# A change to a kernel

A Trainium2 kernel in raw Bass. Each change is traced through the code before it is run; then its result is given, and at the end why.

## The inputs

From the reference program:

~~~python
kernel_name = 'mk_adaln_ffn_d2_seqx_r8_6b408c'
~~~

The reference program's inputs, by name, type and shape:

~~~text
x: float32 [8, 256, 128]
cond_1024: float32 [8, 128]
L0_cond_weight: float32 [128, 128]
L0_ffn_Wqkv: float32 [6, 128, 3072]
L0_ffn_q_scale: float32 [6, 64]
L0_ffn_k_scale: float32 [6, 64]
L0_ffn_Wo: float32 [6, 1024, 128]
L0_ffn_ln_g: float32 [6, 128]
L0_ffn_ln_b: float32 [6, 128]
L0_ffn_W1: float32 [6, 128, 682]
L0_ffn_b1: float32 [6, 682]
L0_ffn_W2: float32 [6, 341, 128]
L0_ffn_b2: float32 [6, 128]
L1_cond_weight: float32 [256, 256]
L1_cond_bias: float32 [256]
L1_ffn_weight: float32 [128, 128]
L1_ffn_bias: float32 [128]
~~~

## The kernel

This version passes the check below. Parts that the changes do not touch are left out, as marked.

~~~python
from contextlib import ExitStack
import numpy as np
import concourse.bass as bass
from concourse import mybir
ALU = mybir.AluOpType
ACT = mybir.ActivationFunctionType
AX = mybir.AxisListType
F32 = mybir.dt.float32
BF16 = mybir.dt.bfloat16
I32 = mybir.dt.int32
P = 128
B, T, D = 8, 256, 128
L = 6
HEADS, DH = 16, 64
INNER = HEADS * DH
W = 32
FF = 341
FB = [(0, 128), (128, 128), (256, 85)]
NG, GB = 2, 4
CH, NC = 64, 4
UT = GB * CH
HP = HEADS // 2
CREDIT = 2
# ... lines 24 to 26 left out
def rope_tables():
    half = np.arange(0, DH, 2, dtype=np.float32)
# ... lines 29 to 34 left out
    scale = (base[None, :] ** power[:, None]).astype(np.float32)
    scale = np.concatenate([scale, scale], -1)
# ... lines 37 to 41 left out
    return np.ascontiguousarray(np.tile(tabs, (GB, 1, 1, 1))).astype(np.float32)
def window_masks():
    i, j = np.arange(W)[:, None], np.arange(2 * W)[None, :]
    inside = (j >= i) & (j <= i + W)
    usual = np.where(inside, 0.0, NEG)
    first = np.where(inside & (j >= W), 0.0, NEG)
    return np.ascontiguousarray(np.tile(np.stack([first, usual], 1), (GB, 1, 1))).astype(np.float32)
def build(nc, xT, condT, w_cond, wqkv, scales, wo, w1, w2, smalls, w_cell, b_cell, w_out, b_out,
          tables, masks, ident, outT):
    with ExitStack() as ctx:
        def sb(name, shape, dt=F32):
            return ctx.enter_context(nc.sbuf_tensor(name, shape, dt))
        def sem(name):
# ... lines 55 to 60 stand in the diff
        edge = sb("edge", [P, NC + 1, B])
        xs = sb("xs", [P, 2, GB, W])
        xs1 = sb("xs1", [P, GB, CH])
        wqkv_s = sb("wqkv_s", [P, 3 * INNER])
        wo_s = sb("wo_s", [P, 8, D])
        w1_s = sb("w1_s", [P, 2 * FF])
        w2_s = sb("w2_s", [P, 3, D])
        small_s = sb("small_s", [P, 9])
# ... lines 69 to 74 left out
        id_b = sb("id_b", [P, P], BF16)
        mean_w = sb("mean_w", [P, P])
        consts = sb("consts", [P, 4])
        warm = sb("warm", [P, 2])
        sq = sb("sq", [P, 2, 1024])
        rot = sb("rot", [P, 2, 1024])
        rot2 = sb("rot2", [P, 2, 1024])
# ... lines 82 to 85 left out
        rn = sb("rn", [P, 4, HEADS])
        qT = sb("qT", [P, 2, HP, GB, W])
        kT = [sb(f"kT{g}", [P, 3, HP, GB, W]) for g in range(NG)]
        v = [sb(f"v{g}", [P, 3, INNER]) for g in range(NG)]
        mx = sb("mx", [P, 2, HEADS])
        sm = sb("sm", [P, 2, HEADS])
        rs = sb("rs", [P, 2, HEADS])
        prob = sb("prob", [P, 2, HEADS, 2 * W])
        probT = sb("probT", [P, 2, 2, HP, 2, W])
        oT = sb("oT", [P, GB, 2, 4, 2, W])
        xc = sb("xc", [P, UT])
        xcs = sb("xcs", [P, UT])
        lv = sb("lv", [P, UT])
        rv = sb("rv", [P, UT])
        xn = sb("xn", [P, UT])
        xg = sb("xg", [P, UT])
        gl = sb("gl", [P, 3, UT])
        hh = sb("hh", [P, 3, UT])
# ... lines 104 to 127 left out
        names = ("xs_ready edge_kept table_ready "
# ... lines 129 to 132 left out
                 "add_K0 add_Q0 add_K1 add_Q1 scaled_K0 scaled_Q0 scaled_K1 scaled_Q1 "
                 "cp_K0 cp_Q0 cp_K1 cp_Q1 cp_V0 cp_V1 "
                 "mm_S0 mm_S1 max0 max1 sub0 sub1 exp0 exp1 sum0 sum1 rec0 rec1 prob0 prob1 probT0 probT1 "
                 "mm_O oT_ready mm_Y x1_ready xs1_body xs1_ready mm_mean xc_ready xcs_ready mm_var lv_ready "
# ... lines 137 to 143 stand in the diff
        loaded = sem("loaded")
        dve_at = sem("dve_at")
        pe_at = sem("pe_at")
        act_at = sem("act_at")
        pool_at = sem("pool_at")
        inp_ready = sem("inp_ready")
# ... lines 150 to 163 left out
        def unit(l, c, g):
            return l * (NC * NG) + c * NG + g
        def after(n):
            return n + 1 + CREDIT
        def group(buf, g, start):
            return buf[:, GB * g:GB * g + GB, bass.ds(start, CH)]
        def by_seq(ap):
# ... lines 171 to 186 stand in the diff
            for dst, src in ((x0[:], xT), (cnd[:, 0, :], condT), (wc_s[:], w_cond), (base_tab[:], tables),
                             (mask_f[:], masks), (id_f[:], ident),
                             (cellx[:], w_cell[0:P, :]), (cellh[:], w_cell[P:2 * P, :]),
                             (cellb[:], b_cell), (bo_s[:], b_out),
# ... lines 191 to 220 stand in the diff
                sp.dma_start(outT[:, bass.ds(k * (CH * B), CH * B)], fin[:]).then_inc(stored, 16)
            sp.wait_ge(stored, 16 * (NC + 1))
        @block.gpsimd
        def _(pool):
# ... lines 225 to 235 left out
            pool.memset(consts[:, 2:3], 1e-8).then_inc(ready, 1)
            for n in names:
                pool.sem_inc(s[n], CREDIT)
            for g in range(NG):
# ... lines 240 to 266 stand in the diff
            pe.matmul(att[:, 0, 0:B], wc2[:], cnd[:, 2, :], start=True, stop=True).then_inc(pe_at, 1)
            pe.wait_ge(dve_at, 12)
            for b in range(B):
                mm = pe.matmul(pair[:, b // 4, 256 * (b % 4):256 * (b % 4) + 256], wc_s[:], xm[:, b, :],
                               start=(b % 2 == 0), stop=True, skip_group_check=True)
            mm.then_inc(pe_at, 1)
            def project(name, w, col, par, n, waits):
                for q, val in waits:
                    pe.wait_ge(q, val)
                for half in range(2):
                    mm = pe.matmul(pair[:, par, 512 * half:512 * half + 512],
                                   xs[:, w].rearrange("p b i -> p (b i)"),
                                   wqkv_s[:, col + 512 * half:col + 512 * half + 512], start=True, stop=True)
                mm.then_inc(s["mm_" + name], 1)
            def turn(t, par, n, waits):
                pe.wait_ge(s["scaled_" + kq[t]], after(n))
                for q, val in waits:
                    pe.wait_ge(q, val)
                for hp in range(HP):
# ... lines 286 to 371 stand in the diff
                            pe.wait_ge(k_kept[g], 16 * (m + 1))
                        else:
                            pe.wait_ge(s["cp_K1"], after(n))
                            pe.wait_ge(s["cp_Q1"], after(n))
                        for r in range(2):
                            pe.matmul(att[:, 2 * w + r, :], id_b[:],
# ... lines 378 to 394 stand in the diff
            with pe.Fori(0, NC) as k:
                for blk in range(2):
                    pe.wait_ge(gate_ready, k * CH + TB * blk + 1)
                    for half in range(2):
# ... lines 399 to 402 left out
                        mm = pe.matmul(out, cellx[:, D * half:D * half + D],
                                       x[:, :, bass.ds(1 + k * CH + TB * blk, TB)].rearrange("p b t -> p t b"),
                                       start=False, stop=False, skip_group_check=True)
                    for t in range(TB * blk, TB * blk + TB):
# ... lines 407 to 409 left out
                        for half in range(2):
                            col = 16 * (t % TB) + 8 * half
                            mm = pe.matmul(att[:, blk, col:col + B], cellh[:, D * half:D * half + D],
# ... lines 413 to 415 left out
                for j in range(4):
                    mm = pe.transpose(pair[:, 0, P * j:P * j + P],
# ... lines 418 to 420 left out
                for j in range(4):
                    mm = pe.transpose(pair[:, 1, P * j:P * j + P],
                                      qz[:, 4 * j:4 * j + 4, :].rearrange("p k j -> p (k j)"), id_f[:])
                mm.then_inc(xd_tr, 1)
                pe.wait_ge(xd_ready, k + 1)
# ... lines 426 to 431 stand in the diff
            act.activation(cnd[:, 3, :], att[:, 0, 0:B], ACT.Ln, bias=consts[:, 2:3]).then_inc(act_at, 1)
            act.wait_ge(act_at, 2)
            act.activation(cnd[:, 4, :], cnd[:, 3, :], ACT.Exp, scale=-0.5).then_inc(act_at, 1)
            def squares(t, n):
                act.wait_ge(s["mm_" + kq[t]], after(n))
                act.wait_ge(s["ss_" + kq[t - 2]], n + CREDIT if t < 2 else after(n))
                act.activation(sq[:, t % 2, :], pair[:, PAIR_OF[t], :], ACT.Square).then_inc(s["sq_" + kq[t]], 1)
            def norms(t, n):
                act.wait_ge(s["ssc_" + kq[t]], after(n))
                act.activation(lg[:, t, :], ss[:, t, :], ACT.Ln, scale=float(2 ** 20)).then_inc(s["ln_" + kq[t]], 1)
                act.wait_ge(s["ln_" + kq[t]], after(n))
# ... lines 443 to 500 stand in the diff
                for t in range(CH):
                    act.wait_ge(cell_mm, k * CH + t + 1)
                    act.activation(gates[:, t % 2, :], att[:, t // TB, 16 * (t % TB):16 * (t % TB) + 16],
                                   ACT.Tanh).then_inc(gate_ready, 1)
        @block.vector
        def _(dve):
            def same(out, in_):
                return dve.tensor_scalar(out, in_, 1.0, None, ALU.mult)
# ... lines 509 to 557 left out
            def layer_start(l):
                dve.wait_ge(s_w["scales"], 16 * (l + 1))
                for k in range(2):
                    ins = dve.tensor_tensor(
                        tab[:, 2 * k:2 * k + 2].rearrange("p k w d -> p (k w) d"),
                        base_tab[:, 2 * k:2 * k + 2].rearrange("p k w d -> p (k w) d"),
                        sc_s[:, k, :].unsqueeze(1).broadcast_to([P, 2 * (T // W), DH]), ALU.mult)
                ins.then_inc(s["table_ready"], 1)
                dve.wait_ge(s["table_ready"], l + 1 + CREDIT)
            def rope(t, n, c):
                w, kind, buf = t // 2, 2 * (1 - t % 2), t % 2
                src = kv_order(pair[:, PAIR_OF[t], :])
                dve.wait_ge(s["sq_" + kq[t]], after(n))
                dve.wait_ge(s["tr_" + kq[t - 2]], n + CREDIT if t < 2 else after(n))
                def table(j):
                    return tab[:, j, bass.ds(2 * c + w, 1), :].broadcast_to([P, HEADS, DH])
                dve.tensor_tensor(kv_order(rot[:, buf, :]), src, table(kind), ALU.mult)
                dve.tensor_tensor(rot2[:, buf, :].rearrange("p (h q x) -> p h q x", q=2, x=DH // 2)[:, :, ::-1, :],
                                  src.rearrange("p h (q x) -> p h q x", q=2),
                                  table(kind + 1).rearrange("p h (q x) -> p h q x", q=2),
                                  ALU.mult).then_inc(s["rope_" + kq[t]], 1)
                dve.tensor_reduce(ss[:, t, :], kv_order(sq[:, buf, :]), AX.X, ALU.add).then_inc(s["ss_" + kq[t]], 1)
                dve.wait_ge(s["ss_" + kq[t]], after(n))
                dve.tensor_scalar(ss[:, t, :], ss[:, t, :], 1e-24, None, ALU.max).then_inc(s["ssc_" + kq[t]], 1)
            def newton(t, n):
                dve.wait_ge(s["ex_" + kq[t]], after(n))
                dve.tensor_tensor(rr[:, t, :], r0[:, t, :], r0[:, t, :], ALU.mult).then_inc(s["n1_" + kq[t]], 1)
                dve.wait_ge(s["n1_" + kq[t]], after(n))
                dve.scalar_tensor_tensor(rr[:, t, :], rr[:, t, :], -0.5, ss[:, t, :], ALU.mult,
                                         ALU.mult).then_inc(s["n2_" + kq[t]], 1)
# ... lines 588 to 593 stand in the diff
                    tn = unit(tl, tc, tg)
# ... lines 595 to 675 stand in the diff
            link(dve.tensor_scalar(cellh[:, 0:D], cellh[:, 0:D], 0.5, None, ALU.mult))
            link(dve.tensor_scalar(cellb[:, 0:D], cellb[:, 0:D], 1.0, 0.5, ALU.add, ALU.mult))
            assert chain[0] == CELL_AT, chain
# ... lines 679 to 683 left out
            with dve.Fori(0, NC) as k:
# ... lines 685 to 699 left out
                dve.tensor_copy(hist[:, 0, :], hist[:, CH, :]).then_inc(hist_kept, 1)
                dve.wait_ge(hist_kept, k + 2)
                dve.wait_ge(out_mm, k + 1)
                dve.wait_ge(stored, 16 * (k + 1))
                dve.scalar_tensor_tensor(fin[:].rearrange("p (t b) -> p t b", b=B),
                                         pair[:, 1, 512:1024].rearrange("p (t b) -> p t b", b=B), bo_s[:],
# ... lines 706 to 711 stand in the diff
           L0_ffn_ln_g, L0_ffn_ln_b, L0_ffn_W1, L0_ffn_b1, L0_ffn_W2, L0_ffn_b2, L1_cond_weight,
           L1_cond_bias, L1_ffn_weight, L1_ffn_bias):
    import concourse.bacc as bacc
# ... lines 715 to 717 left out
    wo = a["L0_ffn_Wo"].reshape(L, 4, 4, 2, 32, D).transpose(0, 2, 4, 1, 3, 5).reshape(L, P, 8 * D)
    w2 = np.zeros((L, P, 3, D), f)
    b1 = np.zeros((L, P, 6), f)
    for k, (f0, fn) in enumerate(FB):
        w2[:, 0:fn, k] = a["L0_ffn_W2"][:, f0:f0 + fn]
        for half in range(2):
            b1[:, 0:fn, 3 * half + k] = a["L0_ffn_b1"][:, FF * half + f0:FF * half + f0 + fn]
    smalls = np.concatenate([a["L0_ffn_ln_g"][:, :, None], a["L0_ffn_ln_b"][:, :, None], b1,
                             a["L0_ffn_b2"][:, :, None]], 2)
    ins = {
        "xT": a["x"].transpose(2, 0, 1), "condT": a["cond_1024"].T, "w_cond": a["L0_cond_weight"],
        "wqkv": a["L0_ffn_Wqkv"], "scales": np.stack([a["L0_ffn_q_scale"], a["L0_ffn_k_scale"]], 1),
        "wo": wo, "w1": a["L0_ffn_W1"], "w2": w2.reshape(L, P, 3 * D), "smalls": smalls,
        "w_cell": a["L1_cond_weight"], "b_cell": a["L1_cond_bias"][None, :], "w_out": a["L1_ffn_weight"],
        "b_out": a["L1_ffn_bias"][:, None], "tables": rope_tables(), "masks": window_masks(),
        "ident": np.eye(P, dtype=f),
    }
    nc = bacc.Bacc("TRN2", target_bir_lowering=False, num_devices=1)
# ... lines 736 to 740 left out
    build(nc, outT=outT, **aps)
    r = run_bass_kernel_spmd(nc, [arrays], core_ids=[0])
    return np.ascontiguousarray(r.results[0]["outT"].reshape(D, T, B).transpose(2, 1, 0))
~~~

## The check

Each version is built for the chip and then run in the instruction-level simulator with its race detector on. The run must end, and the outputs must be finite and agree with the reference within bounds. A version can fail by a data race, a semaphore race, a deadlock, NaN or inf, wrong values, a read of memory that it has not written, or a refusal by the build. The simulator fills memory that was never written with NaN and refuses most reads of bytes that still belong to an earlier tile.

## Change 1, to the kernel above

~~~diff
--- before.py
+++ after.py
@@ -55,6 +55,8 @@
             return ctx.enter_context(nc.semaphore(name))
         att = ctx.enter_context(nc.psum_tensor("att", [P, 4, 512], F32))
         pair = ctx.enter_context(nc.psum_tensor("pair", [P, 2, 1024], F32))
+        bank_y, bank_var, bank_mean = pair[:, 1, 0:UT], pair[:, 1, UT:2 * UT], pair[:, 1, 512:512 + UT]
+        bank_h = [pair[:, 1, 512:1024], pair[:, 0, 0:512], pair[:, 0, 512:1024]]
         x0 = sb("x0", [P, B, T])
         x = sb("x", [P, B, T + 1])
         x1 = sb("x1", [P, B, T + 1])
@@ -137,7 +139,7 @@
                  "rv_ready xn_ready xg_ready mm_H glu hid mm_Z x_ready").split()
         s = {n: sem(n) for n in names}
         kq = ["K0", "Q0", "K1", "Q1"]
-        s_w = {n: sem("load_" + n) for n in ("qkv", "rest", "scales")}
+        s_w = {n: sem("load_" + n) for n in ("V", "K", "Q", "rest", "scales")}
         k_kept = [sem(f"k_kept{g}") for g in range(NG)]
         v_kept = [sem(f"v_kept{g}") for g in range(NG)]
         ready = sem("ready")
@@ -171,16 +173,21 @@
             return ap.rearrange("p (b t) -> p b t", b=GB)
         def kv_order(ap):
             return ap.rearrange("p (h x) -> p h x", x=DH)
-        def walk(eng, layer_start, iteration, layer_end):
-            with eng.Fori(0, L) as l:
+        def walk(eng, layer_start, iteration):
+            layer_start(0)
+            iteration((0, 0, 0), None)
+            iteration((0, 0, 1), (0, 0, 0))
+            with eng.Fori(1, NC) as c:
+                iteration((0, c, 0), (0, c - 1, 1))
+                iteration((0, c, 1), (0, c, 0))
+            with eng.Fori(1, L) as l:
                 layer_start(l)
-                iteration((l, 0, 0), None)
-                with eng.Fori(0, NC - 1) as c:
+                iteration((l, 0, 0), (l - 1, NC - 1, 1))
+                iteration((l, 0, 1), (l, 0, 0))
+                with eng.Fori(1, NC) as c:
+                    iteration((l, c, 0), (l, c - 1, 1))
                     iteration((l, c, 1), (l, c, 0))
-                    iteration((l, c + 1, 0), (l, c, 1))
-                iteration((l, NC - 1, 1), (l, NC - 1, 0))
-                layer_end(l)
-                iteration(None, (l, NC - 1, 1))
+            iteration(None, (L - 1, NC - 1, 1))
         block = ctx.enter_context(nc.Block())
         @block.sync
         def _(sp):
@@ -191,30 +198,33 @@
                              (wq_s[:], w_out.rearrange("o (k j) -> o k j", k=4)),
                              (hist[:, 0, :], condT)):
                 sp.dma_start(dst, src).then_inc(loaded, 16)
-            def layer_start(l):
-                n = unit(l, 0, 0)
-                sp.wait_ge(s["mm_V1"], n + CREDIT)
-                sp.wait_ge(s["mm_Q1"], n + CREDIT)
-                sp.dma_start(wqkv_s[:], wqkv[bass.ds(l, 1)].rearrange("a p n -> p (a n)")).then_inc(s_w["qkv"], 16)
-                sp.wait_ge(s["table_ready"], l + CREDIT)
+            def load_part(l, k, name):
+                sp.dma_start(wqkv_s[:, INNER * k:INNER * (k + 1)],
+                             wqkv[bass.ds(l, 1), :, INNER * k:INNER * (k + 1)].rearrange("a p n -> p (a n)")
+                             ).then_inc(s_w[name], 16)
+            def load_scales(l):
                 sp.dma_start(sc_s[:], scales[bass.ds(l, 1)].rearrange("a k d -> a (k d)").partition_broadcast(P)
                              ).then_inc(s_w["scales"], 16)
+            def load_rest(l):
+                for dst, src in ((wo_s, wo), (w1_s, w1), (w2_s, w2), (small_s, smalls)):
+                    sp.dma_start(dst[:], src[bass.ds(l, 1)].rearrange("a p n -> p (a n)")).then_inc(s_w["rest"], 16)
+            load_part(0, 2, "V")
+            load_part(0, 1, "K")
+            load_part(0, 0, "Q")
+            load_scales(0)
+            load_rest(0)
+            with sp.Fori(1, L) as l:
+                n = unit(l, 0, 0)
+                sp.wait_ge(s["table_ready"], l + CREDIT)
+                load_scales(l)
+                sp.wait_ge(s["mm_V1"], n + CREDIT)
+                load_part(l, 2, "V")
+                sp.wait_ge(s["mm_K1"], n + CREDIT)
+                load_part(l, 1, "K")
+                sp.wait_ge(s["mm_Q1"], n + CREDIT)
+                load_part(l, 0, "Q")
                 sp.wait_ge(s["x_ready"], n + CREDIT)
-                sp.dma_start(wo_s[:], wo[bass.ds(l, 1)].rearrange("a p n -> p (a n)")).then_inc(s_w["rest"], 16)
-                sp.dma_start(w1_s[:], w1[bass.ds(l, 1)].rearrange("a p n -> p (a n)")).then_inc(s_w["rest"], 16)
-                sp.dma_start(w2_s[:], w2[bass.ds(l, 1)].rearrange("a p n -> p (a n)")).then_inc(s_w["rest"], 16)
-                sp.dma_start(small_s[:], smalls[bass.ds(l, 1)].rearrange("a p n -> p (a n)")
-                             ).then_inc(s_w["rest"], 16)
-            def iteration(head, tail):
-                if tail:
-                    g = tail[2]
-                    sp.wait_ge(s["mm_O"], after(unit(*tail)))
-                    sp.dma_start(v[g][:, 0, :], v[g][:, 2, :]).then_inc(v_kept[g], 16)
-                if head:
-                    g = head[2]
-                    sp.wait_ge(s["mm_S1"], after(unit(*head)))
-                    sp.dma_start(kT[g][:, 0], kT[g][:, 2]).then_inc(k_kept[g], 16)
-            walk(sp, layer_start, iteration, lambda l: None)
+                load_rest(l)
             sp.sem_inc(stored, 16)
             with sp.Fori(0, NC) as k:
                 sp.wait_ge(fin_ready, k + 1)
@@ -240,27 +250,25 @@
                 pool.sem_inc(k_kept[g], 16)
                 pool.sem_inc(v_kept[g], 16)
             def iteration(head, tail):
+                if tail:
+                    tn = unit(*tail)
+                    pool.wait_ge(s["rec1"], after(tn))
+                    pool.tensor_tensor(prob[:, 1], prob[:, 1],
+                                       rs[:, 1, :].unsqueeze(2).broadcast_to([P, HEADS, 2 * W]),
+                                       ALU.mult).then_inc(s["prob1"], 1)
                 if head:
                     n = unit(*head)
-                    for a, b in ((0, 1), (2, 3)):
-                        for t in (a, b):
-                            buf = t % 2
-                            pool.wait_ge(s["rope_" + kq[t]], after(n))
-                            pool.tensor_tensor(rot[:, buf, :], rot[:, buf, :], rot2[:, buf, :],
-                                               ALU.add).then_inc(s["add_" + kq[t]], 1)
-                        for t in (a, b):
-                            buf = t % 2
-                            pool.wait_ge(s["norm_" + kq[t]], after(n))
-                            pool.wait_ge(s["add_" + kq[t]], after(n))
-                            pool.tensor_tensor(kv_order(rot[:, buf, :]), kv_order(rot[:, buf, :]),
-                                               rn[:, t, :].unsqueeze(2).broadcast_to([P, HEADS, DH]),
-                                               ALU.mult).then_inc(s["scaled_" + kq[t]], 1)
-                    for w in range(2):
-                        pool.wait_ge(s[f"rec{w}"], after(n))
-                        pool.tensor_tensor(prob[:, w], prob[:, w],
-                                           rs[:, w, :].unsqueeze(2).broadcast_to([P, HEADS, 2 * W]),
-                                           ALU.mult).then_inc(s[f"prob{w}"], 1)
-            walk(pool, lambda l: None, iteration, lambda l: None)
+                    for t in range(4):
+                        buf = t % 2
+                        pool.wait_ge(s["rope_" + kq[t]], after(n))
+                        pool.tensor_tensor(rot[:, buf, :], rot[:, buf, :], rot2[:, buf, :],
+                                           ALU.add).then_inc(s["add_" + kq[t]], 1)
+                        pool.wait_ge(s["norm_" + kq[t]], after(n))
+                        pool.wait_ge(s["add_" + kq[t]], after(n))
+                        pool.tensor_tensor(kv_order(rot[:, buf, :]), kv_order(rot[:, buf, :]),
+                                           rn[:, t, :].unsqueeze(2).broadcast_to([P, HEADS, DH]),
+                                           ALU.mult).then_inc(s["scaled_" + kq[t]], 1)
+            walk(pool, lambda l: None, iteration)
         @block.tensor
         def _(pe):
             pe.wait_ge(dve_at, 4)
@@ -286,86 +294,44 @@
                     mm = pe.transpose(pair[:, par, 128 * hp:128 * hp + 128],
                                       rot[:, t % 2, 128 * hp:128 * hp + 128], id_f[:])
                 mm.then_inc(s["tr_" + kq[t]], 1)
-            def attention_out(n):
-                pe.wait_ge(s["probT1"], after(n))
-                pe.wait_ge(s["probT0"], after(n))
-                pe.wait_ge(s["cp_V1"], after(n))
-                pe.wait_ge(s["sub1"], after(n))
             def iteration(head, tail):
+                if tail:
+                    tl, tc, tg = tail
+                    tn = unit(tl, tc, tg)
                 if head:
                     l, c, g = head
                     n = unit(l, c, g)
                     m = l * NC + c
-                    pe.wait_ge(s["xs_ready"], after(n))
-                    pe.wait_ge(s_w["qkv"], 16 * (l + 1))
-                    project("K0", 0, INNER, 0, n, [(s["cp_K1"], n + CREDIT)])
-                    project("Q0", 0, 0, 1, n, [(s["cp_Q1"], n + CREDIT)])
-                if tail:
-                    tl, tc, tg = tail
-                    tn = unit(tl, tc, tg)
-                    tm = tl * NC + tc
-                    attention_out(tn)
-                    pe.wait_ge(v_kept[tg], 16 * (tm + 1))
-                    pe.matmul(att[:, 0, 0:2], id_b[:], id_b[:, 0:2], start=True, stop=True,
-                              skip_group_check=True)
-                    for w in range(2):
-                        for hp in range(HP):
-                            for r in range(2):
-                                q, row = hp // 2, 2 * (hp % 2) + r
-                                h = 2 * hp + r
-                                for half in range(2):
-                                    for b in range(GB):
-                                        mm = pe.matmul(
-                                            att[32 * row:32 * row + 32, b, 64 * (4 * w + q):64 * (4 * w + q) + 64],
-                                            probT[32 * b:32 * b + 32, w, r, hp, half, :],
-                                            v[tg][32 * b:32 * b + 32, w + half, DH * h:DH * h + DH],
-                                            start=(half == 0), stop=(half == 1), skip_group_check=True)
-                    mm.then_inc(s["mm_O"], 1)
-                if head:
-                    project("V0", 0, 2 * INNER, 0, n, [(s["rope_K0"], after(n))])
-                    turn(0, 1, n, [(s["rope_Q0"], after(n))])
-                    project("K1", 1, INNER, 0, n, [(s["cp_V0"], after(n))])
-                if tail:
-                    pe.wait_ge(s["oT_ready"], after(tn))
-                    pe.wait_ge(s_w["rest"], 64 * (tl + 1))
-                    for k in range(8):
-                        mm = pe.matmul(att[:, 0, 0:UT], wo_s[:, k, :],
-                                       oT[:, :, :, k // 2, k % 2, :].rearrange("p b w i -> p (b w) i"),
-                                       start=(k == 0), stop=(k == 7))
-                    mm.then_inc(s["mm_Y"], 1)
-                if head:
-                    turn(1, 1, n, [(s["cp_K0"], after(n))])
-                    project("Q1", 1, 0, 0, n, [(s["rope_K1"], after(n))])
-                if tail:
-                    pe.wait_ge(s["xs1_ready"], after(tn))
-                    pe.matmul(att[:, 1, 0:UT], mean_w[:], xs1[:].rearrange("p b t -> p (b t)"),
-                              start=True, stop=True).then_inc(s["mm_mean"], 1)
-                if head:
-                    project("V1", 1, 2 * INNER, 1, n, [(s["cp_Q0"], after(n))])
-                if tail:
-                    pe.wait_ge(s["xcs_ready"], after(tn))
-                    pe.matmul(att[:, 2, 0:UT], mean_w[:], xcs[:], start=True, stop=True).then_inc(s["mm_var"], 1)
-                if head:
-                    turn(2, 0, n, [(s["rope_Q1"], after(n))])
-                if tail:
-                    pe.wait_ge(s["xg_ready"], after(tn))
-                    for k, (f0, fn) in enumerate(FB):
-                        for half in (1, 0):
-                            mm = pe.matmul(att[0:fn, 1 + k, UT * half:UT * half + UT],
-                                           w1_s[:, FF * half + f0:FF * half + f0 + fn], xg[:],
-                                           start=(half == 1), stop=True, skip_group_check=True)
-                    mm.then_inc(s["mm_H"], 1)
-                if head:
-                    turn(3, 1, n, [(s["cp_V1"], after(n))])
-                if tail:
-                    pe.wait_ge(s["hid"], after(tn))
-                    for k, (f0, fn) in enumerate(FB):
-                        mm = pe.matmul(att[:, 0, 0:UT], w2_s[0:fn, k, :], hh[0:fn, k, :],
-                                       start=(k == 0), stop=(k == 2))
-                    mm.then_inc(s["mm_Z"], 1)
-                if head:
-                    for w in range(2):
-                        pe.wait_ge(s["x_ready"], n + CREDIT)
+                def attention_out(part):
+                    if not tail:
+                        return
+                    w, quarter = part // 4, part % 4
+                    if quarter == 0:
+                        pe.wait_ge(s[f"probT{w}"], after(tn))
+                        if w == 0:
+                            pe.wait_ge(s["cp_V1"], after(tn))
+                            pe.wait_ge(v_kept[tg], 16 * (tl * NC + tc + 1))
+                            pe.wait_ge(s["sub1"], after(tn))
+                        pe.matmul(att[:, 0, 256 * w:256 * w + 2], id_b[:], id_b[:, 0:2], start=True, stop=True,
+                                  skip_group_check=True)
+                    for hp in (2 * quarter, 2 * quarter + 1):
+                        for r in range(2):
+                            q, row = hp // 2, 2 * (hp % 2) + r
+                            h = 2 * hp + r
+                            for half in range(2):
+                                for b in range(GB):
+                                    mm = pe.matmul(
+                                        att[32 * row:32 * row + 32, b, 64 * (4 * w + q):64 * (4 * w + q) + 64],
+                                        probT[32 * b:32 * b + 32, w, r, hp, half, :],
+                                        v[tg][32 * b:32 * b + 32, w + half, DH * h:DH * h + DH],
+                                        start=(half == 0), stop=(half == 1), skip_group_check=True)
+                    if part == 7:
+                        mm.then_inc(s["mm_O"], 1)
+                def scores(w, hps):
+                    if not head:
+                        return
+                    if hps[0] == 0:
+                        pe.wait_ge(s["oT_ready"], n + CREDIT)
                         if w == 0:
                             pe.wait_ge(s["cp_K0"], after(n))
                             pe.wait_ge(s["cp_Q0"], after(n))
@@ -378,17 +344,83 @@
                                       (mask[:, bass.ds(c, 1)] if w == 0 else mask[:, NC - 1:NC]
                                        ).rearrange("p a h j -> p (a h j)"),
                                       start=True, stop=False, skip_group_check=True)
-                        for hp in range(HP):
-                            for b in range(GB):
-                                for r in range(2):
-                                    mm = pe.matmul(
-                                        att[32 * b:32 * b + 32, 2 * w + r, 64 * hp:64 * hp + 64],
-                                        qT[64 * r:64 * r + 64, w, hp, b, :],
-                                        kT[g][64 * r:64 * r + 64, w:w + 2, hp, b, :],
-                                        start=False, stop=True, skip_group_check=True)
+                    for hp in hps:
+                        for b in range(GB):
+                            for r in range(2):
+                                mm = pe.matmul(
+                                    att[32 * b:32 * b + 32, 2 * w + r, 64 * hp:64 * hp + 64],
+                                    qT[64 * r:64 * r + 64, w, hp, b, :],
+                                    kT[g][64 * r:64 * r + 64, w:w + 2, hp, b, :],
+                                    start=False, stop=True, skip_group_check=True)
+                    if hps[-1] == HP - 1:
                         mm.then_inc(s[f"mm_S{w}"], 1)
+                if head:
+                    pe.wait_ge(s["xs_ready"], after(n))
+                    pe.wait_ge(s_w["V"], 16 * (l + 1))
+                    project("V0", 0, 2 * INNER, 0, n, [(s["hid"], n - 1 + CREDIT), (s["cp_Q1"], n + CREDIT)])
+                    project("V1", 1, 2 * INNER, 1, n, [(s["x_ready"], n - 1 + CREDIT)])
+                    project("K0", 0, INNER, 0, n, [(s_w["K"], 16 * (l + 1)), (s["cp_V0"], after(n))])
+                attention_out(0)
+                if head:
+                    project("Q0", 0, 0, 1, n, [(s_w["Q"], 16 * (l + 1)), (s["cp_V1"], after(n))])
+                attention_out(1)
+                attention_out(2)
+                if head:
+                    project("K1", 1, INNER, 0, n, [(s["rope_K0"], after(n))])
+                    turn(0, 1, n, [(s["rope_Q0"], after(n))])
+                attention_out(3)
+                attention_out(4)
+                if head:
+                    turn(1, 1, n, [(s["cp_K0"], after(n))])
+                    project("Q1", 1, 0, 0, n, [(s["rope_K1"], after(n))])
+                attention_out(5)
+                attention_out(6)
+                attention_out(7)
+                if head:
+                    turn(2, 0, n, [(s["rope_Q1"], after(n))])
+                if tail:
+                    if head:
+                        pe.wait_ge(s["cp_Q0"], after(n))
+                    else:
+                        pe.wait_ge(s["x_ready"], tn + CREDIT)
+                    pe.wait_ge(s_w["rest"], 64 * (tl + 1))
+                    pe.wait_ge(s["oT_ready"], after(tn))
+                    for k in range(8):
+                        mm = pe.matmul(bank_y, wo_s[:, k, :],
+                                       oT[:, :, :, k // 2, k % 2, :].rearrange("p b w i -> p (b w) i"),
+                                       start=(k == 0), stop=(k == 7))
+                    mm.then_inc(s["mm_Y"], 1)
+                if head:
+                    turn(3, 0, n, [(s["cp_K1"], after(n))])
+                if tail:
+                    pe.wait_ge(s["xs1_ready"], after(tn))
+                    pe.matmul(bank_mean, mean_w[:], xs1[:].rearrange("p b t -> p (b t)"),
+                              start=True, stop=True).then_inc(s["mm_mean"], 1)
+                scores(0, range(0, HP // 2))
+                if tail:
+                    pe.wait_ge(s["xcs_ready"], after(tn))
+                    pe.matmul(bank_var, mean_w[:], xcs[:], start=True, stop=True,
+                              skip_group_check=True).then_inc(s["mm_var"], 1)
+                scores(0, range(HP // 2, HP))
+                if tail:
+                    if head:
+                        pe.wait_ge(s["cp_Q1"], after(n))
+                    pe.wait_ge(s["xg_ready"], after(tn))
+                    for k, (f0, fn) in enumerate(FB):
+                        for half in (1, 0):
+                            mm = pe.matmul(bank_h[k][0:fn, UT * half:UT * half + UT],
+                                           w1_s[:, FF * half + f0:FF * half + f0 + fn], xg[:],
+                                           start=(half == 1), stop=True, skip_group_check=True)
+                        mm.then_inc(s["mm_H"], 1)
+                scores(1, range(HP))
+                if tail:
+                    pe.wait_ge(s["hid"], after(tn))
+                    for k, (f0, fn) in enumerate(FB):
+                        mm = pe.matmul(bank_y, w2_s[0:fn, k, :], hh[0:fn, k, :],
+                                       start=(k == 0), stop=(k == 2), skip_group_check=True)
+                    mm.then_inc(s["mm_Z"], 1)
             pe.wait_ge(ready, 2)
-            walk(pe, lambda l: None, iteration, lambda l: None)
+            walk(pe, lambda l: None, iteration)
             pe.wait_ge(q_at, QSTEPS)
             pe.transpose(pair[:, 0, 0:P], qz[:, 0:4, :].rearrange("p k j -> p (k j)"), id_f[:]).then_inc(y_tr, 1)
             pe.wait_ge(dve_at, CELL_AT)
@@ -426,6 +458,10 @@
                 pe.matmul(pair[:, 1, 512:1024], wdT[:], xdT[:], start=True, stop=True).then_inc(out_mm, 1)
         @block.scalar
         def _(act):
+            def load_set(number):
+                act.add_instruction(mybir.InstLoadActFuncSet(name=nc.get_next_instruction_name(),
+                                                             act_func_set_id=number))
+            load_set(LN_EXP_SET)
             act.wait_ge(ready, 1)
             act.activation(warm[:, 1:2], warm[:, 0:1], ACT.Ln).then_inc(act_at, 1)
             act.wait_ge(pe_at, 1)
@@ -443,58 +479,63 @@
                 act.activation(r0[:, t, :], lg[:, t, :], ACT.Exp, bias=consts[:, 0:1],
                                scale=-0.5).then_inc(s["ex_" + kq[t]], 1)
             def iteration(head, tail):
+                if tail:
+                    tg, tn = tail[2], unit(*tail)
                 if head:
                     l, c, g = head
                     n = unit(l, c, g)
                     m = l * NC + c
+                    act.wait_ge(s["mm_V0"], after(n))
+                    act.activation(v[g][:, 1, :], pair[:, 0, :], ACT.Copy).then_inc(s["cp_V0"], 1)
+                    act.wait_ge(s["mm_V1"], after(n))
+                    act.wait_ge(v_kept[g], 16 * (m + 1))
+                    act.activation(v[g][:, 2, :], pair[:, 1, :], ACT.Copy).then_inc(s["cp_V1"], 1)
                     squares(0, n)
                     squares(1, n)
                     norms(0, n)
                     norms(1, n)
-                    act.wait_ge(s["mm_V0"], after(n))
-                    act.activation(v[g][:, 1, :], pair[:, 0, :], ACT.Copy).then_inc(s["cp_V0"], 1)
+                    squares(2, n)
                     act.wait_ge(s["tr_K0"], after(n))
                     act.activation(kT[g][:, 1].rearrange("p h b i -> p (h b i)"), pair[:, 1, :],
                                    ACT.Copy).then_inc(s["cp_K0"], 1)
-                    squares(2, n)
+                    norms(2, n)
                     act.wait_ge(s["tr_Q0"], after(n))
                     act.activation(qT[:, 0].rearrange("p h b i -> p (h b i)"), pair[:, 1, :],
                                    ACT.Copy).then_inc(s["cp_Q0"], 1)
                     squares(3, n)
-                    norms(2, n)
-                if tail:
-                    tn = unit(*tail)
-                    act.wait_ge(s["xc_ready"], after(tn))
-                    act.activation(xcs[:], xc[:], ACT.Square).then_inc(s["xcs_ready"], 1)
-                if head:
-                    act.wait_ge(s["mm_V1"], after(n))
-                    act.wait_ge(v_kept[g], 16 * (m + 1))
-                    act.activation(v[g][:, 2, :], pair[:, 1, :], ACT.Copy).then_inc(s["cp_V1"], 1)
                     norms(3, n)
                 if tail:
-                    act.wait_ge(s["mm_var"], after(tn))
-                    act.activation(lv[:], att[:, 2, 0:UT], ACT.Ln, bias=consts[:, 1:2]).then_inc(s["lv_ready"], 1)
-                    act.wait_ge(s["lv_ready"], after(tn))
-                    act.activation(rv[:], lv[:], ACT.Exp, scale=-0.5).then_inc(s["rv_ready"], 1)
+                    act.wait_ge(s["mm_O"], after(tn))
+                    act.dma_start(v[tg][:, 0, :], v[tg][:, 2, :]).then_inc(v_kept[tg], 16)
                 if head:
                     act.wait_ge(s["tr_K1"], after(n))
                     act.wait_ge(k_kept[g], 16 * (m + 1))
                     act.activation(kT[g][:, 2].rearrange("p h b i -> p (h b i)"), pair[:, 0, :],
                                    ACT.Copy).then_inc(s["cp_K1"], 1)
-                if tail:
-                    act.wait_ge(s["mm_H"], after(tn))
+                    act.wait_ge(s["tr_Q1"], after(n))
+                    act.activation(qT[:, 1].rearrange("p h b i -> p (h b i)"), pair[:, 0, :],
+                                   ACT.Copy).then_inc(s["cp_Q1"], 1)
+                if tail:
+                    act.wait_ge(s["xc_ready"], after(tn))
+                    act.activation(xcs[:], xc[:], ACT.Square).then_inc(s["xcs_ready"], 1)
+                    act.wait_ge(s["mm_var"], after(tn))
+                    act.activation(lv[:], bank_var, ACT.Ln, bias=consts[:, 1:2]).then_inc(s["lv_ready"], 1)
+                    act.wait_ge(s["lv_ready"], after(tn))
+                    act.activation(rv[:], lv[:], ACT.Exp, scale=-0.5).then_inc(s["rv_ready"], 1)
+                    load_set(GELU_SET)
                     for k, (f0, fn) in enumerate(FB):
-                        act.activation(gl[0:fn, k, :], att[0:fn, 1 + k, UT:2 * UT], ACT.Gelu,
+                        act.wait_ge(s["mm_H"], 3 * tn + k + 1 + CREDIT)
+                        act.activation(gl[0:fn, k, :], bank_h[k][0:fn, UT:2 * UT], ACT.Gelu,
                                        bias=small_s[0:fn, 5 + k:6 + k]).then_inc(s["glu"], 1)
-                    act.activation(warm[:, 1:2], warm[:, 0:1], ACT.Ln)
-                if head:
-                    act.wait_ge(s["tr_Q1"], after(n))
-                    act.activation(qT[:, 1].rearrange("p h b i -> p (h b i)"), pair[:, 1, :],
-                                   ACT.Copy).then_inc(s["cp_Q1"], 1)
-                    for w in range(2):
-                        act.wait_ge(s[f"sub{w}"], after(n))
-                        act.activation(prob[:, w], prob[:, w], ACT.Exp, scale=8.0).then_inc(s[f"exp{w}"], 1)
-            walk(act, lambda l: None, iteration, lambda l: None)
+                    load_set(LN_EXP_SET)
+                if head:
+                    act.wait_ge(s["sub0"], after(n))
+                    act.activation(prob[:, 0], prob[:, 0], ACT.Exp, scale=8.0).then_inc(s["exp0"], 1)
+                    act.wait_ge(s["mm_S1"], after(n))
+                    act.dma_start(kT[g][:, 0], kT[g][:, 2]).then_inc(k_kept[g], 16)
+                    act.wait_ge(s["sub1"], after(n))
+                    act.activation(prob[:, 1], prob[:, 1], ACT.Exp, scale=8.0).then_inc(s["exp1"], 1)
+            walk(act, lambda l: None, iteration)
             act.wait_ge(ready, 2)
             act.sem_inc(gate_ready, 1)
             with act.Fori(0, NC) as k:
@@ -588,6 +629,34 @@
                 dve.wait_ge(s["n2_" + kq[t]], after(n))
                 dve.scalar_tensor_tensor(rn[:, t, :], rr[:, t, :], 1.5, r0[:, t, :], ALU.add,
                                          ALU.mult).then_inc(s["norm_" + kq[t]], 1)
+            def tokens(c, g, n):
+                dve.wait_ge(s["mm_Q1"], n + CREDIT)
+                dve.wait_ge(s["x_ready"], n - 2 + CREDIT)
+                same(xs[0:64], group(x, g, 1 + c * CH)[0:64].rearrange("p b (w i) -> p w b i", w=2))
+                same(xs[64:P], group(x, g, c * CH)[64:P].rearrange("p b (w i) -> p w b i", w=2))
+                same(edge[64:P, bass.ds(c + 1, 1), GB * g:GB * g + GB],
+                     x[64:P, GB * g:GB * g + GB, bass.ds((c + 1) * CH, 1)].rearrange("p b o -> p o b")).then_inc(s["edge_kept"], 1)
+                dve.wait_ge(s["edge_kept"], after(n))
+                same(xs[64:P, 0, :, 0], edge[64:P, bass.ds(c, 1), GB * g:GB * g + GB].rearrange(
+                    "p o b -> p (o b)")).then_inc(s["xs_ready"], 1)
+            def softmax_start(w, n):
+                scores = att[:, 2 * w:2 * w + 2, :].rearrange("p r (h j) -> p (r h) j", j=2 * W)
+                dve.wait_ge(s[f"mm_S{w}"], after(n))
+                dve.tensor_reduce(mx[:, w, :], scores, AX.X, ALU.max).then_inc(s[f"max{w}"], 1)
+                dve.wait_ge(s[f"max{w}"], after(n))
+                dve.tensor_tensor(prob[:, w], scores,
+                                  mx[:, w, :].unsqueeze(2).broadcast_to([P, HEADS, 2 * W]),
+                                  ALU.subtract).then_inc(s[f"sub{w}"], 1)
+            def softmax_sums(w, n):
+                dve.wait_ge(s[f"exp{w}"], after(n))
+                dve.tensor_reduce(sm[:, w, :], prob[:, w], AX.X, ALU.add).then_inc(s[f"sum{w}"], 1)
+                dve.wait_ge(s[f"sum{w}"], after(n))
+                dve.reciprocal(rs[:, w, :], sm[:, w, :]).then_inc(s[f"rec{w}"], 1)
+            def turn_probs(w, n):
+                dve.wait_ge(s["mm_O"], n + CREDIT)
+                dve.wait_ge(s[f"prob{w}"], after(n))
+                dve.transpose(probT[:, w].rearrange("p r h q i -> p (r h q i)"),
+                              prob[:, w].rearrange("p h j -> p (h j)")).then_inc(s[f"probT{w}"], 1)
             def iteration(head, tail):
                 if tail:
                     tl, tc, tg = tail
@@ -595,81 +664,67 @@
                 if head:
                     l, c, g = head
                     n = unit(l, c, g)
-                    dve.wait_ge(s["mm_V1"], n + CREDIT)
-                    dve.wait_ge(s["x_ready"], n - 1 + CREDIT)
-                    same(xs[0:64], group(x, g, 1 + c * CH)[0:64].rearrange("p b (w i) -> p w b i", w=2))
-                    same(xs[64:P], group(x, g, c * CH)[64:P].rearrange("p b (w i) -> p w b i", w=2))
-                    same(edge[64:P, bass.ds(c + 1, 1), GB * g:GB * g + GB],
-                         x[64:P, GB * g:GB * g + GB, bass.ds((c + 1) * CH, 1)].rearrange("p b o -> p o b")).then_inc(s["edge_kept"], 1)
-                    dve.wait_ge(s["edge_kept"], after(n))
-                    same(xs[64:P, 0, :, 0], edge[64:P, bass.ds(c, 1), GB * g:GB * g + GB].rearrange(
-                        "p o b -> p (o b)")).then_inc(s["xs_ready"], 1)
                     rope(0, n, c)
+                if tail:
+                    turn_probs(1, tn)
+                if head:
                     rope(1, n, c)
-                if tail:
-                    dve.wait_ge(s["mm_O"], tn + CREDIT)
-                    for w in range(2):
-                        dve.wait_ge(s[f"prob{w}"], after(tn))
-                        dve.transpose(probT[:, w].rearrange("p r h q i -> p (r h q i)"),
-                                      prob[:, w].rearrange("p h j -> p (h j)")).then_inc(s[f"probT{w}"], 1)
-                if head:
                     newton(0, n)
                     newton(1, n)
+                    rope(2, n, c)
+                    newton(2, n)
+                    rope(3, n, c)
                 if tail:
                     dve.wait_ge(s["mm_O"], after(tn))
                     for b in range(GB):
                         ins = dve.transpose(oT[:, b].rearrange("p w q e i -> p (w q e i)"), att[:, b, :])
                     ins.then_inc(s["oT_ready"], 1)
                 if head:
-                    rope(2, n, c)
+                    newton(3, n)
                 if tail:
                     dve.wait_ge(s["mm_Y"], after(tn))
-                    dve.tensor_tensor(group(x1, tg, 1 + tc * CH), by_seq(att[:, 0, 0:UT]), group(x, tg, 1 + tc * CH),
-                        ALU.add).then_inc(s["x1_ready"], 1)
+                    dve.tensor_tensor(group(x1, tg, 1 + tc * CH), by_seq(bank_y), group(x, tg, 1 + tc * CH),
+                                      ALU.add).then_inc(s["x1_ready"], 1)
                     dve.wait_ge(s["x1_ready"], after(tn))
                     same(xs1[0:64], group(x1, tg, 1 + tc * CH)[0:64])
                     same(xs1[64:P], group(x1, tg, tc * CH)[64:P]).then_inc(s["xs1_ready"], 1)
-                if head:
-                    rope(3, n, c)
-                if tail:
                     dve.wait_ge(s["mm_mean"], after(tn))
-                    dve.tensor_tensor(xc[:], xs1[:].rearrange("p b t -> p (b t)"), att[:, 1, 0:UT],
+                    dve.tensor_tensor(xc[:], xs1[:].rearrange("p b t -> p (b t)"), bank_mean,
                                       ALU.subtract).then_inc(s["xc_ready"], 1)
-                if head:
-                    newton(2, n)
-                if tail:
                     dve.wait_ge(s["rv_ready"], after(tn))
                     dve.tensor_tensor(xn[:], xc[:], rv[:], ALU.mult).then_inc(s["xn_ready"], 1)
                     dve.wait_ge(s["xn_ready"], after(tn))
                     dve.tensor_scalar(xg[:], xn[:], small_s[:, 0:1], small_s[:, 1:2], ALU.mult,
                                       ALU.add).then_inc(s["xg_ready"], 1)
                 if head:
-                    newton(3, n)
+                    softmax_start(0, n)
                 if tail:
                     for k, (f0, fn) in enumerate(FB):
                         dve.wait_ge(s["glu"], 3 * tn + k + 1 + CREDIT)
-                        ins = dve.scalar_tensor_tensor(hh[0:fn, k, :], att[0:fn, 1 + k, 0:UT],
+                        ins = dve.scalar_tensor_tensor(hh[0:fn, k, :], bank_h[k][0:fn, 0:UT],
                                                        small_s[0:fn, 2 + k:3 + k], gl[0:fn, k, :],
                                                        ALU.add, ALU.mult)
                     ins.then_inc(s["hid"], 1)
+                if head:
+                    if g == 0:
+                        tokens(c, 1, n + 1)
+                    else:
+                        tokens((c + 1) % NC if isinstance(c, int) else dve.snap((c + 1) % NC), 0, n + 1)
+                    softmax_start(1, n)
+                if tail:
                     dve.wait_ge(s["mm_Z"], after(tn))
-                    dve.scalar_tensor_tensor(group(x, tg, 1 + tc * CH), by_seq(att[:, 0, 0:UT]), small_s[:, 8:9], group(x1, tg, 1 + tc * CH),
-                        ALU.add, ALU.add).then_inc(s["x_ready"], 1)
-                if head:
-                    for w in range(2):
-                        scores = att[:, 2 * w:2 * w + 2, :].rearrange("p r (h j) -> p (r h) j", j=2 * W)
-                        dve.wait_ge(s[f"mm_S{w}"], after(n))
-                        dve.tensor_reduce(mx[:, w, :], scores, AX.X, ALU.max).then_inc(s[f"max{w}"], 1)
-                        dve.wait_ge(s[f"max{w}"], after(n))
-                        dve.tensor_tensor(prob[:, w], scores,
-                                          mx[:, w, :].unsqueeze(2).broadcast_to([P, HEADS, 2 * W]),
-                                          ALU.subtract).then_inc(s[f"sub{w}"], 1)
-                    for w in range(2):
-                        dve.wait_ge(s[f"exp{w}"], after(n))
-                        dve.tensor_reduce(sm[:, w, :], prob[:, w], AX.X, ALU.add).then_inc(s[f"sum{w}"], 1)
-                        dve.wait_ge(s[f"sum{w}"], after(n))
-                        dve.reciprocal(rs[:, w, :], sm[:, w, :]).then_inc(s[f"rec{w}"], 1)
-            walk(dve, layer_start, iteration, lambda l: None)
+                    dve.scalar_tensor_tensor(group(x, tg, 1 + tc * CH), by_seq(bank_y), small_s[:, 8:9],
+                                             group(x1, tg, 1 + tc * CH), ALU.add, ALU.add).then_inc(s["x_ready"], 1)
+                if head:
+                    softmax_sums(0, n)
+                    dve.wait_ge(s["rec0"], after(n))
+                    dve.tensor_tensor(prob[:, 0], prob[:, 0],
+                                      rs[:, 0, :].unsqueeze(2).broadcast_to([P, HEADS, 2 * W]),
+                                      ALU.mult).then_inc(s["prob0"], 1)
+                    softmax_sums(1, n)
+                    turn_probs(0, n)
+            tokens(0, 0, 0)
+            walk(dve, layer_start, iteration)
             dve.wait_ge(s["x_ready"], after(L * NC * NG - 1))
             link(dve.tensor_tensor(x[:, :, 1:T + 1], x[:, :, 1:T + 1], x0[:], ALU.add))
             link(dve.tensor_scalar(cellx[:, 0:D], cellx[:, 0:D], 0.5, None, ALU.mult))
@@ -706,6 +761,8 @@
                                          x[:, :, bass.ds(1 + k * CH, CH)].rearrange("p b t -> p t b"),
                                          ALU.add, ALU.add).then_inc(fin_ready, 1)
 QSTEPS = 14
+LN_EXP_SET = 6
+GELU_SET = 10
 CELL_AT = 28
 PAIR_OF = (0, 1, 0, 0)
 def kernel(x, cond_1024, L0_cond_weight, L0_ffn_Wqkv, L0_ffn_q_scale, L0_ffn_k_scale, L0_ffn_Wo,
~~~

### Trace

1. Hunks in order.
 - PSUM names: `bank_y`, `bank_var`, `bank_mean` and `bank_h` are views into `pair`; the tail leaves `att` except for attention output.
 - `s_w` gains "V", "K" and "Q" in place of "qkv".
 - `walk`: the tail is pipelined across layers and the `layer_end` argument is gone.
 - SP: split weight loads; the K/V keep DMAs move to ACT.
 - Pool: `prob1` is scaled at the next head; `prob0` moves to DVE.
 - PE: new order, attention output in eight parts, scores split.
 - ACT: explicit table loads, `mm_H` counted three per unit.
 - DVE: `tokens` runs one unit ahead; the softmax is split.
 - Constants 6 and 10 for the table sets.

2. Walk. Units are n = 8l + 2c + g. The pairs are (0,-), (1,0), then c=1..3 gives (2,1), (3,2) up to (7,6). Layer 1 begins (8,7), (9,8), and the end is (-,47). Every unit is head once and tail once, and all engines that call `walk` use the same order.

3. SP loads. For l=1, n=8: scales wait for `table_ready` >= 3, which is one real increment above CREDIT. V waits for `mm_V1` >= 10, so unit 7 has read it; K and Q likewise. "rest" waits for `x_ready` >= 10, reached in iteration (8,7). Does that iteration need rest(1)? Its tail has `tl`=0 and waits for 64, already loaded. Its head needs V, K and Q, which are issued before the `x_ready` wait. No cycle, and the last reader of `small_s` is the op that raises `x_ready`.

4. `tokens(c,g,n)`. It runs in iteration n-1, before tail n-2 writes `x`. The shifted half reads column 64c, which belongs to chunk c-1, unit n-2. Is the stale or new value a problem? `same(xs[64:P, 0, :, 0], edge[...])` replaces that column with the value saved by `tokens` of n-2. The other columns come from unit n-8, covered by `x_ready` >= n-2+CREDIT. The later write of `x` is on the same queue, after an `edge_kept` wait.
 `xs` has one copy: `mm_Q1` >= n+CREDIT covers Q1 of n-1, the last projection there, and TensorE matmuls complete in program order, as the Trainium skill's TensorE page states. The extra `tokens(0,0,48)` waits for `mm_Q1` >= 50, which unit 47 supplies; edge index c+1 is at most 4 of 5 slots. For c=3 the modulo gives 0, the next layer's first chunk.

5. First `tokens(0,0,0)`. `mm_Q1` >= 2 comes from Pool's `sem_inc` after its printed memset. The wait on `x` itself lies in left-out lines 509 to 557; the verdict does not rest on it.

6. `pair[:,0]`, in order: V0, K0, K1, Q1, K1 turned, Q1 turned, `bank_h[1]`, `bank_h[2]`.
 - V0 waits for `hid` >= n+1 (units to n-2) and `cp_Q1`.
 - K0 waits for `cp_V0`; K1 for `rope_K0`, and rope itself waits for `sq_K0`, so both readers are done.
 - Q1 waits for `rope_K1`; turn(2,0) for `rope_Q1`; turn(3,0) for `cp_K1`; H for `cp_Q1`.
 For the last tail, PE waited for `cp_Q1` of 47 in `scores(1)`. Closed.

7. `pair[:,1]`: V1, Q0, K0 turned, Q0 turned, Y, mean, var, H0, Z. V1 waits for `x_ready` to n-2, Q0 for `cp_V1`, turn(0,1) for `rope_Q0`, turn(1,1) for `cp_K0`, Y for `cp_Q0`.
 Y and var share a 2 KiB bank. Var waits for `xcs_ready`, which follows DVE's read of Y through `xs1_ready` and `xc_ready`. Z waits for `hid`, after ACT's Ln read. H0 covers the mean's bytes, but `xg_ready` follows `xc_ready`. PE writes H(k+1) while ACT reads H(k) in another bank, and DVE reads bank k only after `glu` k. No collision.

8. `att`. Attention output of tail n-1 waits for `sub1`, after which both score halves have been read. Its half 0 and half 1 are adjacent per bank and quadrant, so another `start` cannot fall between them. The w=1 dummy writes columns 256 and 257 of bank 0 before that half's matmuls overwrite them, and no group is open then. Scores wait for `oT_ready` >= n+2, so unit n-1's output is transposed out. `scores(0)` split around var leaves its group open, but var writes `pair`. DVE reads banks 0 and 1 while PE writes 2 and 3.

9. `mm_H`. `then_inc` now stands in the `k` loop: three per unit. ACT waits for 3*tn+k+3; for tn=0: 3, 4, 5 against credit 2 plus 1, 2, 3. It matches, and no other wait uses `mm_H`.

10. Keep DMAs on ACT. V: after `mm_O`(tn) slot 2 goes to slot 0; the next writer of slot 2 waits for `v_kept` 16*(m+1), and PE waits for it before reading. `cp_V0`(n) needs unit n-2's read finished: ACT waited for `mm_O`(n-2) in iteration n-1. K: after `mm_S1`(n); `cp_K1` of n+2 waits for `k_kept`. One DMA is in flight per semaphore. `qT` is overwritten only after that `mm_S1` wait too.

11. `prob`. `softmax_start(1,n)` overwrites `prob[:,1]` after `turn_probs(1,tn)`, which waited for Pool's `prob1`; DVE's wait for `mm_O`(tn) stands between them, and PE raises `mm_O`(tn) after its wait for `probT1`. That wait also frees `rs[:,1]`. `prob0` is raised by DVE and awaited by `turn_probs(0,n)`. `probT` waits for `mm_O` of the previous unit in both calls.

12. Deadlock, iteration (n, n-1). DVE: rope0 needs K0; `turn_probs(1)` needs Pool's first op, which needs the previous `rec1`; rope1 needs Q0, behind `attention_out(0)`, which needs `probT0`, `cp_V1`, `sub1` and `v_kept` from earlier iterations. `newton(0)` and `newton(1)` need ACT norms 0 and 1, before ACT's wait for `tr_K0`. rope2 needs K1 and `tr_K0`; `newton(2)` follows `cp_K0`; rope3 needs Q1, `cp_Q0` and `squares(3)`. `mm_O` is raised before turn(2). `newton(3)` follows `oT_ready`, turn(3) needs `scaled_Q1`, and `cp_Q1` precedes ACT's `xc_ready` wait. `softmax_start(0)` precedes the hid work and PE raises `mm_S0` before H. `scores(1)` precedes Z on PE, as `softmax_start(1)` precedes `mm_Z` on DVE. No cycle found.

13. Legality. GpSimd touches only SBUF; each DVE op has at most one PSUM tensor. The table loads name sets 6 and 10; a missing function gives wrong results on the chip, but nothing printed shows those numbers wrong. `snap((c + 1) % NC)` depends on builder support that is not visible.

14. Weighing. No fault follows from the printed lines. The riskiest new access is `tokens` reading `x` one unit early, closed by the `edge` replacement and `x_ready` >= n-2+CREDIT. Remaining doubt is the set numbers and the register modulo. The forecast is a pass.

Verdict before the run: it passes the check (chance of passing: 80 in 100).

### Result

The version failed with a semaphore race.

~~~text
SemaphoreRace: The program ends on core 0 but no engine of the core is ordered after these semaphore increments. Wait for each on core 0 before the program ends (a plain Pool drain also waits for Pool's own DMAs):
  semaphore $203 k_kept0: Activation (I-5507) (incremented it to 400)
  semaphore $204 k_kept1: Activation (I-5581) (incremented it to 400)
  semaphore $205 v_kept0: Activation (I-5550) (incremented it to 400)
  semaphore $206 v_kept1: Activation (I-5589) (incremented it to 400)
~~~

## Trying a fix

The message says that no engine is ordered after the increments to 400 of `k_kept0` (I-5507), `k_kept1` (I-5581), `v_kept0` (I-5550) and `v_kept1` (I-5589). Each starts at Pool's 16 and gets one keep DMA for each of L * NC = 24 values of m: 16 + 24 * 16 = 400. The waits are for 16 * (m + 1), and m ends at 23, so they stop at 384. The change moved these DMAs from SP to ACT. On SP the output DMAs, whose `stored` count is awaited, followed them in the same queue, which likely ordered the old increments. On ACT no printed DMA or wait follows. The repair can await 400 on all four. ACT issued them, so its queue, right after `walk`, is the plain place.

~~~diff
--- before.py
+++ after.py
@@ -537,4 +537,7 @@
                     act.activation(prob[:, 1], prob[:, 1], ACT.Exp, scale=8.0).then_inc(s["exp1"], 1)
             walk(act, lambda l: None, iteration)
+            for g in range(NG):
+                act.wait_ge(k_kept[g], 16 * (L * NC + 1))
+                act.wait_ge(v_kept[g], 16 * (L * NC + 1))
             act.wait_ge(ready, 2)
             act.sem_inc(gate_ready, 1)
~~~

The waits need 16 * (6 * 4 + 1) = 400, exactly the count in all four lines, and every increment is issued earlier on ACT, so none can deadlock. No buffer, instruction count limit or earlier order changes. The message comes from the end of the program, so the run got that far; what it may still hide is a wrong output value, chiefly from the table set numbers or the modulo. A pass is likely. Chance of passing: 91 in 100.

The patched version passed the check.

The pass confirms that waits for 400 on all four semaphores end the race; it was not run on a chip. They cure the fault with real ordering: ACT starts its cell phase only after the last copies have completed. "On ACT no printed DMA or wait follows" is false: `act.wait_ge(ready, 2)` follows, but none on these semaphores. "every increment is issued earlier on ACT" leaves out Pool's 16. SP's old cover remains a guess.

## Why change 1 failed

The deciding rule comes from the message: each DMA's semaphore increment needs some engine ordered after it before the program ends. A wait for a smaller count of the same semaphore does not give that for the last one.

Before the change the same arithmetic held on SP. There `sp.wait_ge(stored, 16 * (NC + 1))` likely covered the last copies, because SP's later output stores use the same queue and the Trainium skill's DMA page says that a semaphore write lands after every earlier write of its DMA engine.

On a chip nothing printed reads the last copies, and the cell phase still follows, so outputs are likely right (not run).

The trace in hindsight. Step 10 stopped short. It checked each keep DMA against "the next writer of slot 2" and PE's read, and concluded "One DMA is in flight per semaphore". That holds, but each wait on `v_kept` or `k_kept` for a unit's copy stands in a successor two units later, and units 46 and 47 have none. Running the last trip with numbers would have shown it.

The move from SP to ACT, which step 1 recorded, should have raised the question of what followed these DMAs on each queue. Step 12 looked only for waits that could never be met, not for increments without a wait.

Step 14's "No fault follows from the printed lines" and its forecast of a pass were therefore false. It placed the doubt on `tokens`, the set numbers and the register modulo; the patched version leaves all three as they were and passes.

To carry over. When DMAs move to another engine's queue, compare each semaphore's final value with the largest value any wait asks for, and check whether an awaited later DMA on the old queue was what covered the last one.
